# A change to a kernel

A Trainium2 kernel in Tile for eight cores. Each change is traced through the code before it is run; then its result is given, and at the end why.

## The inputs

From the reference program:

~~~python
kernel_name = 'mk_metaformer_d1_conv_nhwc256_08bf8b'
~~~

The reference program's inputs, by name, type and shape, before any split over the cores:

~~~text
x: bfloat16 [8, 64, 64, 256]
L0_conv_mask_h: bfloat16 [8, 64, 64]
L0_conv_mask_w: bfloat16 [8, 64, 64]
L0_conv_Wq: bfloat16 [256, 256]
L0_conv_bq: bfloat16 [256]
L0_conv_Wk: bfloat16 [256, 256]
L0_conv_bk: bfloat16 [256]
L0_conv_Wv: bfloat16 [256, 256]
L0_conv_bv: bfloat16 [256]
L0_conv_Wlepe: bfloat16 [5, 5, 1, 256]
L0_conv_blepe: bfloat16 [256]
L0_conv_Wo: bfloat16 [256, 256]
L0_conv_bo: bfloat16 [256]
L0_ffn_gate_w: bfloat16 [256, 8]
L0_ffn_gate_b: bfloat16 [8]
L0_ffn_w1: bfloat16 [8, 256, 1024]
L0_ffn_b1: bfloat16 [8, 1024]
L0_ffn_w2: bfloat16 [8, 1024, 256]
L0_ffn_b2: bfloat16 [8, 256]
~~~

## The kernel

This version passes the check below. Parts that the changes do not touch are left out, as marked.

~~~python
import numpy as np
import concourse.bass as bass
import concourse.tile as tile
from concourse import mybir
from concourse.ap import dram_disjoint_views
from concourse.libnrt import (
    PhysicalAddress,
    get_dma_mask_from_physical,
    logical_to_physical_core_id,
)
BF = mybir.dt.bfloat16
F32 = mybir.dt.float32
I32 = mybir.dt.int32
U32 = mybir.dt.uint32
ACT = mybir.ActivationFunctionType
ALU = mybir.AluOpType
AX = mybir.AxisListType
ET = mybir.EngineType
PSUM = bass.MemoryType.PSUM
DRAM = bass.MemoryType.DRAM
CAP = 5120.0
NX = (20, 12)
WST = (0, 40)
WX = (40, 24)
NT = (27, 19)
HOLD = 7
SC = 32.0 ** -0.5
def input_shard_spec():
    return {"x": (("core_a", "core_b", "hbm"), None, None, None)}
def kernel(tc, ins, outs):
# ... lines 31 to 54 left out
    with (
        tc.tile_pool(name="const", bufs=1) as cst,
        tc.tile_pool(name="dram", bufs=1, space=DRAM) as dr,
        tc.tile_pool(name="big", bufs=1) as big,
    ):
        ck = cst.tile([128, 684], BF, name="ck")
# ... lines 61 to 66 left out
        HM = ck[:, 680:684]
        ids = cst.tile([128, 36], F32, name="ids")
        iota = cst.tile([128, 128], BF, name="iota")
        lowm = cst.tile([128, 8], F32, name="lowm")
        x1d = [dr.tile([128 * NX[X], 512], BF, name=f"x1d{X}") for X in range(2)]
        fin = [dr.tile([64 * WX[X], 256], BF, name=f"fin{X}") for X in range(2)]
        land = [dr.tile([8, 64 * WX[X], 256], BF, name=f"land{X}") for X in range(2)]
        v1d = dr.tile([64, 64, 264], BF, name="v1d")
        v0d = dr.tile([64, 64, 264], BF, name="v0d")
        od = dr.tile([64, 64, 256], BF, name="od")
        kpd = dr.tile([256, 128], BF, name="kpd")
        vd = dr.tile([256, 16, 289], BF, name="vd")
        ld = dr.tile([128, 32, 256], BF, name="ld")
        KB = 1024
        o = 0
        def at(name, shape, dt, off):
            return big.tile(shape, dt, name=name, offset=off)
# ... lines 84 to 86 left out
        O_QT = O_B6 + 18560
        O_KT = O_QT + 16 * KB
        O_V = O_KT + 16 * KB + 512
        O_B5 = O_V + 16896
        O_B7 = O_B5 + 18560
        O_LE = O_B7 + 32 * KB
        O_END = O_LE + 16 * KB
# ... lines 94 to 97 left out
        V = at("V", [128, 32, 264], BF, O_V)
# ... lines 99 to 102 left out
        WoT = cst.tile([128, 2, 264], BF, name="WoT")
        b2p = cst.tile([128, 2048], BF, name="b2p")
        gw = cst.tile([128, 2, 8], BF, name="gw")
        mT = cst.tile([128, 2, 8, 64], BF, name="mT")
        gsum = cst.tile([128, 8], F32, name="gsum")
        gbb = cst.tile([128, 8], F32, name="gbb")
        b1T = cst.tile([128, 64], F32, name="b1T")
        bT = cst.tile([128, 10], F32, name="bT")
        bkS = cst.tile([128, 2], F32, name="bkS")
        addc = cst.tile([128, 264], F32, name="addc")
        logx = cst.tile([128, 32, 8], F32, name="logx")
        rden = cst.tile([128, 64, 8], F32, name="rden")
        with (
            tc.tile_pool(name="pp1", bufs=2, space=PSUM) as pp,
            tc.tile_pool(name="wk1", bufs=2) as wk1,
            tc.manual_schedule(engines={ET.Pool}),
        ):
            WT = wk1.tile([128, 3, 2, 256], BF, name="WT", bufs=1)
            xts = []
            for g in range(8):
                xt = wk1.tile([128, 4, 256], BF, name="xt", bufs=3)
# ... lines 124 to 132 left out
            br = wk1.tile([10, 128], BF, name="br", bufs=1)
# ... lines 134 to 151 left out
            for wi in range(4):
                wn = wns[wi]
                for kc in range(2):
                    pt = pp.tile([128, 512], BF, name="pt")
# ... lines 156 to 159 left out
            pt = pp.tile([128, 512], BF, name="pt")
# ... lines 161 to 165 left out
            for kc in range(2):
                pt = pp.tile([128, 512], BF, name="pt")
# ... lines 168 to 178 left out
            def ln(g):
# ... lines 180 to 182 left out
                mv = wk1.tile([128, 4, 2], F32, name="mv")
                for i in range(4):
                    st = wk1.tile([128, 6], F32, name="st")
                    nc.vector.bn_stats(st[:], xt[:, i, :])
                    nc.vector.bn_aggr(mv[:, i, :], st[:])
                sd = wk1.tile([128, 4], F32, name="sd")
                nc.vector.tensor_scalar_add(sd[:], mv[:, :, 1], 1e-6)
                nc.scalar.sqrt(sd[:], sd[:])
                rs = wk1.tile([128, 4], F32, name="rs")
# ... lines 192 to 196 left out
                for kc in range(2):
                    pt = pp.tile([128, 512], BF, name="pt")
# ... lines 199 to 201 left out
            def proj(g):
                cs = slice(g * 512, (g + 1) * 512)
                for wi, dst, bias, sc in ((0, qT, bT[:, 0:2], 1.0), (1, kT, bkS[:], SC)):
                    for mc in range(2):
                        pq = pp.tile([128, 512], F32, name="pq", bufs=3)
# ... lines 207 to 209 left out
                for i2 in range(2):
                    pv = pp.tile([128, 512], F32, name="pv")
# ... lines 212 to 218 left out
            def keep_v(g):
                for pr in range(2):
                    nc.sync.dma_start(v0d[8 * g:8 * g + 8].rearrange("(t par) w c -> par w t c", par=2)[pr], V[pr * 64:(pr + 1) * 64, 4 * g:4 * g + 4, :])
# ... lines 222 to 227 left out
            for mc in range(2):
                xv = [xhT[:, kc, :].rearrange("p (h w) -> p h w", w=64) for kc in range(2)]
                for hi in range(4):
                    for w2 in range(2):
                        h0, w0 = (hi + 2) % 4, (2 * w2 + 2) % 4
                        H0, W0 = (1 if hi < 2 else 0), (1 if w2 == 0 else 0)
                        pq = pp.tile([128, 512], F32, name="pq", bufs=3)
# ... lines 235 to 253 left out
            b1n = wk1.tile([64, 128], BF, name="b1n", bufs=1)
            nc.sync.dma_start(b1n[:], ins["L0_ffn_b1"].rearrange("e (f p) -> (e f) p", p=128))
            pt = pp.tile([128, 512], BF, name="pt")
            nc.tensor.transpose(pt[:, 0:64], b1n[:], ident[0:64, 0:64])
            nc.vector.tensor_copy(b1T[:], pt[:, 0:64])
            for ai, nm in enumerate(("mask_w", "mask_h")):
                mn = wk1.tile([128, 4, 2, 64], BF, name="mn")
# ... lines 261 to 263 left out
                pt = pp.tile([128, 512], BF, name="pt")
# ... lines 265 to 272 left out
            for mc in range(2):
                pg = pp.tile([128, 512], F32, name="pv")
# ... lines 275 to 277 left out
            bsum = wk1.tile([128, 2], F32, name="bsum", bufs=1)
            nc.vector.tensor_tensor(bsum[:], bT[:, 4:6], bT[:, 8:10], ALU.add)
            bb = wk1.tile([128, 2, 2, 128], BF, name="bb", bufs=1)
            bh = wk1.tile([128, 2], BF, name="bh", bufs=1)
            bl = wk1.tile([128, 2], BF, name="bl", bufs=1)
# ... lines 283 to 287 left out
            pg = pp.tile([128, 512], F32, name="pv")
# ... lines 289 to 292 left out
            bob = wk1.tile([128, 2, 128], BF, name="bob", bufs=1)
            ones = wk1.tile([128, 128], BF, name="ones", bufs=1)
# ... lines 295 to 297 left out
            pg = pp.tile([128, 512], F32, name="pv")
# ... lines 299 to 301 left out
            pg = pp.tile([128, 512], F32, name="pv")
# ... lines 303 to 309 left out
        with (
            tc.tile_pool(name="pps", bufs=2, space=PSUM) as pps,
            tc.tile_pool(name="ppa", bufs=2, space=PSUM) as ppa,
            tc.tile_pool(name="ppc", bufs=2, space=PSUM) as ppc,
            tc.tile_pool(name="wk2", bufs=2) as wk2,
        ):
            Lb = at("Lb", [128, 32, 256], BF, O_B5)
            def conv(g2):
                pc = ppc.tile([128, 2, 256], F32, name="pc")
# ... lines 319 to 333 left out
            def scores(ai, g, q_, k_):
                P = wk2.tile([128, 4, 512], BF, name="P")
                for r2 in range(2):
                    S = pps.tile([128, 2, 512], F32, name="S")
# ... lines 338 to 354 left out
            def value_tile(ai, t, P, v_, dst):
                tt = t % 4
                A = ppa.tile([128, 264], F32, name="A")
# ... lines 358 to 370 left out
            def row_values(g, P):
                for t in range(4 * g, 4 * g + 4):
                    value_tile(0, t, P, V, V[:, t, :].rearrange("p (n c) -> p n c", c=33)[:, :, 0:32])
                for pr in range(2):
                    nc.sync.dma_start(v1d[8 * g:8 * g + 8].rearrange("(t par) w c -> par w t c", par=2)[pr], V[pr * 64:(pr + 1) * 64, 4 * g:4 * g + 4, :])
            xTs = [at(f"xTg{i}", [128, 2, 512], BF, O_LE + 6144 + 2048 * i) for i in range(2)]
            def gate_in(g):
                xT = xTs[g % 2]
                for kc in range(2):
                    pt = ppc.tile([128, 512], BF, name="pc")
                    for i in range(4):
                        nc.tensor.transpose(pt[:, i * 128:(i + 1) * 128], x2[:, 4 * g + i, kc * 128:(kc + 1) * 128], ident)
                    nc.scalar.copy(xT[:, kc, :], pt[:])
                return xT
            def gate_out(g, xT):
                pl = ppa.tile([128, 4, 8], F32, name="A")
                for i in range(4):
                    for kc in range(2):
                        nc.tensor.matmul(pl[:, i, :], lhsT=xT[:, kc, i * 128:(i + 1) * 128], rhs=gw[:, kc, :], start=(kc == 0), stop=(kc == 1))
                nc.vector.tensor_tensor(logx[:, 4 * g:4 * g + 4, :], pl[:], addc[:, 256:264].unsqueeze(1).to_broadcast([128, 4, 8]), ALU.add)
                for i in range(4):
                    nc.gpsimd.tensor_tensor(x2[:, 4 * g + i, :], x2[:, 4 * g + i, :], addc[:, 0:256], ALU.add)
            qT2 = at("qT2", [128, 2, 4096], BF, O_B1)
            kT2 = at("kT2", [128, 2, 4096], BF, O_B6)
            with tc.manual_schedule(engines={ET.PE, ET.Pool}):
# ... lines 396 to 419 left out
                for c in range(4):
                    ws = slice(c * 16, (c + 1) * 16)
                    for mc in range(2):
                        nc.gpsimd.tensor_copy(
                            kT2[:, mc, c * 1024:(c + 1) * 1024].rearrange("p (w h) -> p w h", h=64),
                            kT[:, mc, :].rearrange("p (h w) -> p w h", w=64)[:, ws, :])
            V2 = at("V2", [128, 32, 264], BF, O_V)
            for c in range(4):
                for pr in range(2):
                    nc.sync.dma_start(V2[pr * 64:(pr + 1) * 64, c * 8:(c + 1) * 8, :], v1d[:].rearrange("h (wp par) c -> par h wp c", par=2)[pr, :, c * 8:(c + 1) * 8, :])
            W1 = at("W1", [128, 8, 2048], BF, O_B7)
            for e in range(8):
                nc.sync.dma_start(W1[:, e, :].rearrange("p (k f) -> p k f", k=2), ins["L0_ffn_w1"][e].rearrange("(k p) f -> p k f", p=128))
            pay = [at("pay0", [128, NX[0], 512], BF, O_QT), at("pay1", [128, NX[1], 512], BF, O_QT + 1024 * NX[0])]
            st8 = wk2
            sm = {}
            def sml(name, shape, dt=F32):
                if name not in sm:
                    sm[name] = cst.tile(shape, dt, name="sm_" + name)
                return sm[name]
            def gate_choice(X):
                n, NTH = NX[X], NT[X]
                s = lambda nm, sh, dt=F32: sml(f"{nm}{X}", sh, dt)
                bce = lambda ap: ap.unsqueeze(2).to_broadcast([128, n, 8])
                bct = lambda ap: ap.unsqueeze(1).to_broadcast([128, n, 8])
                lg, mv = s("lg", [128, n, 8]), s("mv", [128, n, 2])
                rs = s("rs", [128, n])
                tmp = sml("tmp", [128, NX[0], 8])[:, 0:n, :]
                nc.vector.tensor_scalar_add(rs[:], mv[:, :, 1], 1e-5)
                nc.scalar.sqrt(rs[:], rs[:])
                nc.vector.reciprocal(rs[:], rs[:])
                th, x1 = pay[X][:, :, 0:256], pay[X][:, :, 256:512]
                nmr = s("nmr", [128, n])
                nc.vector.scalar_tensor_tensor(nmr[:], mv[:, :, 0], -1.0, rs[:], ALU.mult, ALU.mult)
                nc.vector.tensor_tensor(tmp[:], bce(mv[:, :, 0]), bct(gsum[:]), ALU.mult)
                nc.vector.tensor_tensor(lg[:], lg[:], tmp[:], ALU.subtract)
                nc.vector.tensor_tensor(lg[:], lg[:], bce(rs[:]), ALU.mult)
                nc.vector.tensor_tensor(lg[:], lg[:], bct(gbb[:]), ALU.add)
                mx = s("mx", [128, n])
                nc.vector.tensor_reduce(mx[:], lg[:], AX.X, ALU.max)
                nc.vector.tensor_tensor(lg[:], lg[:], bce(mx[:]), ALU.subtract)
                rev = sml("rev", [128, 8])
                if X == 0:
                    nc.gpsimd.iota(rev[:], pattern=[[-1, 8]], base=8, channel_multiplier=0, allow_small_or_imprecise_dtypes=True)
                nc.vector.tensor_scalar(tmp[:], lg[:], 0.0, None, ALU.is_ge)
                nc.vector.tensor_tensor(tmp[:], tmp[:], bct(rev[:]), ALU.mult)
                nc.vector.tensor_reduce(mx[:], tmp[:], AX.X, ALU.max)
                oh = s("oh", [128, n, 8])
                nc.vector.tensor_tensor(oh[:], tmp[:], bce(mx[:]), ALU.is_equal)
                prb = s("prb", [128, n])
                nc.scalar.activation(tmp[:], lg[:], ACT.Exp)
                nc.vector.tensor_reduce(prb[:], tmp[:], AX.X, ALU.add)
                nc.vector.reciprocal(prb[:], prb[:])
                for t in range(n):
                    nc.scalar.activation(th[:, t, :], x1[:, t, :], ACT.Identity, bias=nmr[:, t:t + 1], scale=rs[:, t:t + 1])
                nc.sync.dma_start(x1d[X][:].rearrange("(p t) c -> p t c", p=128), pay[X][:])
                ohb = s("ohb", [128, n, 8], BF)
                nc.vector.tensor_copy(ohb[:], oh[:])
                a, b = sml("pa", [128, NX[0], 8])[:, 0:n], sml("pb", [128, NX[0], 8])[:, 0:n]
                nc.vector.tensor_copy(a[:], oh[:])
                for k in (1, 2, 4, 8, 16)[:5 - X]:
                    nc.vector.tensor_tensor(b[:, k:, :], a[:, k:, :], a[:, :n - k, :], ALU.add)
                    nc.vector.tensor_copy(b[:, :k, :], a[:, :k, :])
                    a, b = b, a
                pex = s("pex", [128, n, 8], BF)
                nc.vector.tensor_tensor(pex[:], a[:], oh[:], ALU.subtract)
                rt = s("rt", [128, 8], BF)
                nc.vector.tensor_copy(rt[:], a[:, n - 1, :])
                rtb = s("rtb", [128, n, 8], BF)
                nc.vector.tensor_copy(rtb[:], bct(rt[:]))
            def slots(X):
                n, NTH = NX[X], NT[X]
                s = lambda nm, sh, dt=F32: sml(f"{nm}{X}", sh, dt)
                bct = lambda ap: ap.unsqueeze(1).to_broadcast([128, n, 8])
                tmp = sml("tmp", [128, NX[0], 8])[:, 0:n, :]
                rtb, pex, ohb, rt, oh, prb = (sm[f"{k}{X}"] for k in ("rtb", "pex", "ohb", "rt", "oh", "prb"))
                onesb = sm["onesb"]
                pr_ = ppc.tile([128, n, 8], F32, name="pc")
                nc.tensor.matmul(pr_[:], lhsT=M1, rhs=rtb[:], start=True, stop=False)
                nc.tensor.matmul(pr_[:], lhsT=M2, rhs=pex[:], start=False, stop=False)
                nc.tensor.matmul(pr_[:], lhsT=M3, rhs=ohb[:], start=False, stop=True)
                rk = s("rk", [128, n, 8])
                nc.vector.tensor_copy(rk[:], pr_[:])
                pc_ = ppc.tile([128, 8], F32, name="pc")
                nc.tensor.matmul(pc_[:], lhsT=onesb[:], rhs=rt[:], start=True, stop=True)
                cnt = s("cnt", [128, 8])
                nc.vector.tensor_copy(cnt[:], pc_[:])
                ci = s("ci", [128, 8], I32)
                nc.vector.tensor_scalar(tmp[:, 0, :], cnt[:], 127.0, None, ALU.add)
                nc.vector.tensor_copy(ci[:], tmp[:, 0, :])
                nc.vector.tensor_scalar(ci[:], ci[:], 7, None, ALU.arith_shift_right)
                cum = s("cum", [128, 9])
                nc.vector.memset(cum[:], 0.0)
                nc.vector.tensor_copy(cum[:, 1:9], ci[:])
                for e in range(1, 8):
                    nc.vector.tensor_tensor(cum[:, e + 1:e + 2], cum[:, e + 1:e + 2], cum[:, e:e + 1], ALU.add)
                base = s("base", [128, 8])
                nc.vector.tensor_scalar(base[:], cum[:, 0:8], 128.0, None, ALU.mult)
                nc.vector.tensor_tensor(tmp[:], rk[:], bct(base[:]), ALU.add)
                nc.vector.tensor_tensor(tmp[:], tmp[:], oh[:], ALU.mult)
                slf = s("slf", [128, n])
                nc.vector.tensor_reduce(slf[:], tmp[:], AX.X, ALU.add)
                sli, ln = s("sli", [128, n], I32), s("ln", [128, n])
                nc.vector.tensor_copy(sli[:], slf[:])
                lni = s("lni", [128, n], I32)
                nc.vector.tensor_scalar(lni[:], sli[:], 127, None, ALU.bitwise_and)
                nc.vector.tensor_copy(ln[:], lni[:])
                nc.vector.tensor_scalar(sli[:], sli[:], 7, None, ALU.arith_shift_right)
                tj = s("tj", [128, n])
                nc.vector.tensor_copy(tj[:], sli[:])
                io = iota[:, 0:NTH]
                ge = sml("ge", [128, NT[0], 7])[:, 0:NTH]
                nc.vector.tensor_tensor(ge[:], io.unsqueeze(2).to_broadcast([128, NTH, 7]), cum[:, 1:8].unsqueeze(1).to_broadcast([128, NTH, 7]), ALU.is_ge)
                ef = s("ef", [128, NTH])
                nc.vector.tensor_reduce(ef[:], ge[:], AX.X, ALU.add)
                ei = s("ei", [128, NTH], I32)
                nc.vector.tensor_copy(ei[:], ef[:])
                q6 = s("q6", [128, n, 6], BF)
                nc.vector.tensor_copy(q6[:, :, 0:3], ids[:, 32:35].unsqueeze(1).to_broadcast([128, n, 3]))
                nc.vector.tensor_copy(q6[:, :, 3], iota[:, 0:n])
                nc.vector.tensor_copy(q6[:, :, 4], prb[:])
                nc.vector.tensor_tensor(tmp[:, :, 0], prb[:], q6[:, :, 4], ALU.subtract)
                nc.vector.tensor_copy(q6[:, :, 5], tmp[:, :, 0])
            def holders(X):
                n, NTH = NX[X], NT[X]
                s = lambda nm, sh, dt=F32: sml(f"{nm}{X}", sh, dt)
                ln, tj, q6 = (sm[f"{k}{X}"] for k in ("ln", "tj", "q6"))
                pi = ppc.tile([128, NTH, 6], F32, name="pc")
                for t in range(n):
                    o1 = wk2.tile([128, 128], BF, name="o1", bufs=2)
                    (nc.gpsimd if t % 3 == 2 else nc.vector).tensor_scalar(o1[:], iota[:], ln[:, t:t + 1], None, ALU.is_equal)
                    o3 = wk2.tile([128, 32, 6], BF, name="o3", bufs=3)
                    nc.vector.scalar_tensor_tensor(o3[:, 0:NTH, :], iota[:, 0:NTH].unsqueeze(2).to_broadcast([128, NTH, 6]), tj[:, t:t + 1], q6[:, t, :].unsqueeze(1).to_broadcast([128, NTH, 6]), ALU.is_equal, ALU.mult)
                    nc.tensor.matmul(pi[:], lhsT=o1[:], rhs=o3[:, 0:NTH, :], start=(t == 0), stop=(t == n - 1))
                sq = s("sq", [128, NTH, 6])
                nc.vector.tensor_copy(sq[:], pi[:])
                gi, di, ri, pb_ = s("gi", [128, NTH], U32), s("di", [128, NTH], U32), s("ri", [128, NTH]), s("pb_", [128, NTH])
                fa, fb = s("fa", [128, NTH]), s("fb", [128, NTH])
                nc.vector.tensor_scalar(fa[:], sq[:, :, 0], float(n), float(-n), ALU.mult, ALU.add)
                nc.vector.tensor_tensor(fa[:], fa[:], sq[:, :, 3], ALU.add)
                nc.vector.tensor_scalar(fa[:], fa[:], 0.0, None, ALU.max)
                nc.vector.tensor_copy(gi[:], fa[:])
                nc.vector.scalar_tensor_tensor(fb[:], sq[:, :, 3], 2.0, sq[:, :, 2], ALU.mult, ALU.add)
                nc.vector.scalar_tensor_tensor(fa[:], sq[:, :, 1], float(WX[X]), fb[:], ALU.mult, ALU.add)
                nc.vector.tensor_scalar(ri[:], sq[:, :, 0], 0.5, 1e6, ALU.is_lt, ALU.mult)
                nc.vector.tensor_tensor(fa[:], fa[:], ri[:], ALU.add)
                nc.vector.tensor_copy(di[:], fa[:])
                nc.vector.scalar_tensor_tensor(ri[:], sq[:, :, 1], 64.0, fb[:], ALU.mult, ALU.add)
                nc.vector.tensor_scalar(ri[:], ri[:], float(WST[X]), None, ALU.add)
                nc.vector.tensor_tensor(pb_[:], sq[:, :, 4], sq[:, :, 5], ALU.add)
            def col_value(t, P):
                value_tile(1, t, P, V2, V2[:, t, 0:256].rearrange("p (n c) -> p n c", c=32))
            oTs = {}
            oTb = [at(f"oT{i}", [128, 2, 4, 128], BF, O_B5 + 2048 * i) for i in range(2)]
            def project_a(g):
                po = ppc.tile([128, 2, 4, 128], BF, name="pc")
                for tt in range(4):
                    for kc in range(2):
                        nc.tensor.transpose(po[:, kc, tt, :], V2[:, 4 * g + tt, kc * 128:(kc + 1) * 128], ident)
                oT = oTb[g % 2]
                for pair in range(2):
                    w4 = 2 * g + pair
                    for kc in range(2):
                        lsl = lepeT[:, kc, :, :, w4 * 16:(w4 + 1) * 16].rearrange("p ho w h -> p w ho h")
                        v = lambda z: z[:, kc, 2 * pair:2 * pair + 2, :].rearrange("p t (par ho h) -> p (t par) ho h", par=2, ho=4)
                        nc.vector.tensor_tensor(v(oT), v(po), lsl, ALU.add)
                oTs[g] = oT
            def project_pair(g, pair):
                X = 0 if g < 5 else 1
                oT = oTs[g]
                th = 4 * g - WST[X] // 2 + 2 * pair
                py = ppc.tile([128, 2, 256], F32, name="pc")
                for i in range(2):
                    tt = 2 * pair + i
                    nc.tensor.matmul(py[:, i, :], lhsT=ident, rhs=x2[:, 4 * g + tt, :], start=True, stop=False)
                    for kc in range(2):
                        nc.tensor.matmul(py[:, i, :], lhsT=oT[:, kc, tt, :], rhs=WoT[:, kc, 0:256], start=False, stop=(kc == 1))
                nc.scalar.copy(pay[X][:, th:th + 2, 256:512], py[:])
            def project_rest(g):
                X = 0 if g < 5 else 1
                lg, mv = sml(f"lg{X}", [128, NX[X], 8]), sml(f"mv{X}", [128, NX[X], 2])
                oT = oTs[g]
                th = 4 * g - WST[X] // 2
                pl = ppc.tile([128, 4, 8], F32, name="pc")
                for tt in range(4):
                    for kc in range(2):
                        nc.tensor.matmul(pl[:, tt, :], lhsT=oT[:, kc, tt, :], rhs=WoT[:, kc, 256:264], start=(kc == 0), stop=(kc == 1))
                nc.vector.tensor_tensor(lg[:, th:th + 4, :], pl[:], logx[:, 4 * g:4 * g + 4, :], ALU.add)
                st = wk2.tile([128, 4, 6], F32, name="st2")
                for tt in range(4):
                    nc.vector.bn_stats(st[:, tt, :], pay[X][:, th + tt, 256:512])
                for tt in range(4):
                    nc.vector.bn_aggr(mv[:, th + tt, :], st[:, tt, :])
            rchk = at("rchk", [128, 480], F32, O_B5 + 4096)
            onesb = sml("onesb", [128, 128], BF)
            nc.vector.memset(onesb[:], 1.0)
            def denominators(lo, hi, nm):
                c = cst.tile([128, 1], F32, name="bad" + nm)
                r = rden[:, lo:hi, :].rearrange("p t n -> p (t n)")
                w = rchk[:, 0:(hi - lo) * 8]
                nc.vector.tensor_scalar(w, r, 1e-30, 1e20, ALU.max, ALU.min)
                nc.vector.tensor_tensor(w, w, r, ALU.not_equal)
                nc.vector.tensor_reduce(c[:], w, AX.X, ALU.max)
                return c
            def exact(ai):
# ... lines 625 to 630 left out
                PT = t_("PT", [64, 8, 64], BF, 5632)
                vr = t_("vr", [64, 264], BF, 6656)
                ob = t_("ob", [64, 264], BF, 7200)
                mx = t_("mx", [64, 8], F32, 7744)
                nc.sync.dma_start(mk[:], ins["L0_conv_" + ("mask_w", "mask_h")[ai]].rearrange("n q k -> q n k"))
                nc.vector.memset(ob[:], 1.0)
                if ai == 0:
                    loops = (4, 16)
                    qv = qT2[:].rearrange("p k (w j) -> p j k w", j=64)
                    kv = kT2[:].rearrange("p k (w h) -> p h k w", h=64)
                else:
                    loops = (1, 64)
                    qv = qT2[:].rearrange("p k (w ho h4) -> p w k h4 ho", ho=4, h4=16)
                    kv = kT2[:].rearrange("p k (w h) -> p w k h", h=64)
                with tc.For_i(0, loops[0]) as lo:
                    with tc.For_i(0, loops[1]) as li:
                        if ai == 0:
                            jq, jk = lo * 16 + li, li * 4 + lo
                            nc.vector.tensor_copy(qs[:], qv[:, bass.ds(jq, 1)].rearrange("p o k w -> p (o k) w"))
                            nc.sync.dma_start(vr[:], v0d[bass.ds(jk, 1)].rearrange("o w c -> (o w) c"))
                        else:
                            jk = li
                            for kc in range(2):
# ... lines 654 to 658 left out
                        S = pps.tile([128, 2, 512], F32, name="S")
# ... lines 660 to 668 left out
                        pt = ppc.tile([128, 8, 64], BF, name="pc")
# ... lines 670 to 672 left out
                        A = ppa.tile([128, 264], F32, name="A")
# ... lines 674 to 681 left out
            def redo():
                exact(0)
                exact(1)
                for pr in range(2):
                    for ho in range(4):
                        p0 = pr * 64 + ho * 16
                        nc.sync.dma_start(V2[p0:p0 + 16, :, 0:256], od[:].rearrange("(wp par) (h4 ho) c -> par ho h4 wp c", par=2, ho=4)[pr, ho])
                for g in range(8):
                    project_a(g)
                    project_pair(g, 0)
                    project_pair(g, 1)
                    project_rest(g)
            every = cst.tile([128, 8, 8], F32, name="every")
            def count_tokens():
                cnt = cst.tile([128, 8], F32, name="cnt")
                nc.vector.tensor_tensor(cnt[:], sm["cnt0"][:], sm["cnt1"][:], ALU.add)
                with tc.collective(replica_groups=[list(range(8))], shared_outs=[every[:]], sems=1) as cc:
                    (recv,) = cc.sems
                    inc = cc.remote_dma_broadcast_einops(every[:], cnt[:], remote_sem=recv, repeat="R p f -> S p R f")
                    cc.wait_inc(recv, inc, acquire=[every[:]])
            scl = []
            def cut_rows():
                prev = cst.tile([128, 8], F32, name="prev")
                ev = cst.tile([128, 8, 8], F32, name="ev")
                nc.vector.tensor_tensor(ev[:], every[:], lowm[:].unsqueeze(2).to_broadcast([128, 8, 8]), ALU.mult)
                nc.vector.tensor_reduce(prev[:], ev[:].rearrange("p r e -> p e r"), AX.X, ALU.add)
                ext = ppc.tile([128, 2, 8], F32, name="pc")
                nc.tensor.matmul(ext[:, 0, :], lhsT=M1, rhs=sm["rt1"][:], start=True, stop=True)
                nc.tensor.matmul(ext[:, 1, :], lhsT=M1, rhs=sm["rt0"][:], start=True, stop=False)
                nc.tensor.matmul(ext[:, 1, :], lhsT=M2, rhs=sm["rt0"][:], start=False, stop=True)
                cutp = cst.tile([128, 2, 8], F32, name="cutp")
                for X in range(2):
                    off = cst.tile([128, 8], F32, name=f"off{X}")
                    nc.vector.tensor_tensor(off[:], ext[:, X, :], prev[:], ALU.add)
                    rk, oh = sm[f"rk{X}"], sm[f"oh{X}"]
                    nc.vector.tensor_tensor(rk[:], rk[:], off[:].unsqueeze(1).to_broadcast([128, NX[X], 8]), ALU.add)
                    nc.vector.tensor_scalar(rk[:], rk[:], CAP, None, ALU.is_lt)
                    nc.vector.tensor_tensor(rk[:], rk[:], oh[:], ALU.mult)
                    rid1 = cst.tile([128, NX[X]], F32, name=f"rid1{X}")
                    nc.vector.tensor_scalar(rid1[:], ids[:, WST[X] // 2:WST[X] // 2 + NX[X]], 1.0, None, ALU.add)
                    nc.vector.tensor_tensor(rk[:], rk[:], rid1[:].unsqueeze(2).to_broadcast([128, NX[X], 8]), ALU.mult)
                    nc.vector.tensor_reduce(cutp[:, X, :], rk[:].rearrange("p t e -> p e t"), AX.X, ALU.max)
                cut = cst.tile([128, 8], F32, name="cut")
                nc.vector.tensor_tensor(cut[:], cutp[:, 0, :], cutp[:, 1, :], ALU.max)
                cuta = cst.tile([128, 8], F32, name="cuta")
                sm["cuta"] = cuta
                nc.gpsimd.partition_all_reduce(cuta[:], cut[:], channels=128, reduce_op=bass.bass_isa.ReduceOp.max)
            def capacity():
                cuta = sm["cuta"]
                for X in range(2):
                    NTH = NT[X]
                    ct = cst.tile([128, NTH], F32, name=f"cutt{X}")
                    eq = sml("eq", [128, NT[0], 8])[:, 0:NTH]
                    i8 = sml("i8", [128, 8])
                    if X == 0:
                        nc.gpsimd.iota(i8[:], pattern=[[1, 8]], base=0, channel_multiplier=0, allow_small_or_imprecise_dtypes=True)
                    nc.vector.tensor_tensor(eq[:], sm[f"ef{X}"][:].unsqueeze(2).to_broadcast([128, NTH, 8]), i8[:].unsqueeze(1).to_broadcast([128, NTH, 8]), ALU.is_equal)
                    nc.vector.tensor_tensor(eq[:], eq[:], cuta[:].unsqueeze(1).to_broadcast([128, NTH, 8]), ALU.mult)
                    nc.vector.tensor_reduce(ct[:], eq[:], AX.X, ALU.add)
                    nc.vector.tensor_tensor(ct[:], sm[f"ri{X}"][:], ct[:], ALU.is_lt)
                    nc.vector.tensor_tensor(ct[:], ct[:], sm[f"pb_{X}"][:], ALU.mult)
                    scl.append(ct)
            w1ss = [at(f"w1s{i}", [128, 2048], BF, (O_QT, O_QT + 4096, O_QT + 8192, O_LE + 10240, O_V + 12800)[i]) for i in range(5)]
            hTs = [at(f"hT{i}", [128, 8, 128], BF, O_QT + 12288 + 2048 * i) for i in range(3)]
            yhs = [at(f"yh{i}", [128, 256], F32, O_B5 + 1024 * i) for i in range(HOLD)]
            xfts = [at(f"xft{i}", [128, 512], BF, (O_B5 + 1024 * (HOLD + i)) if i < 10 else (O_V + 3584 + 1024 * (i - 10))) for i in range(19)]
            xft1 = [at(f"xg{i}", [128, 512], BF, (O_X2 + 1024 * i) if i < 16 else (O_V + 512 + 1024 * (i - 16))) for i in range(NT[1])]
            nc.sync.dma_start(b2p[0:1, :], ins["L0_ffn_b2"].rearrange("(o e) d -> o (e d)", o=1))
            W2all = at("W2all", [128, 8 * 2048], BF, O_B1)
            for e in range(8):
                nc.sync.dma_start(W2all[:, e * 2048:(e + 1) * 2048].rearrange("p (k d) -> p k d", k=8), ins["L0_ffn_w2"][e].rearrange("(k p) d -> p k d", p=128))
            maps = [{l: logical_to_physical_core_id(l, n4, trn_type="TRN2") for l in range(128)} for n4 in (0, 1)]
            groups = [list(range(8))]
            def after_rows(i_, X):
                for z in scat[X]:
                    tc.add_manual_dep(i_.ins, z.ins.name, mybir.DependencyInfo(mybir.DependencyClass.Sync, mybir.DependencyReason.DATA), reason="rows of every tile")
            def send(cc, X):
                arr = cc.sems[X]
                for arm in tc.SwitchCoreId([ET.Pool]):
# ... lines 761 to 764 left out
                    if r:
                        pa = PhysicalAddress.from_phys(root, node_id=arm.node_id_4)
                        rd_ = cc.remote_dma(land[X][r].rearrange("(p a) c -> p (a c)", p=128), fin[X][:].rearrange("(p a) c -> p (a c)", p=128), remote_sem=arr, pid=pa.pnc, routing_id=pa.rid, dma_engine_mask=get_dma_mask_from_physical(me, root))
                        after_rows(rd_, X)
                    else:
                        if X == 0:
                            cc.wait_entry_barrier(synchronizes=[land[0][:], land[1][:]])
# ... lines 772 to 775 left out
            def flush(X):
                with tc.If(pid == 0):
                    for r2 in range(8):
                        src = land[X][r2] if r2 else fin[X][:]
                        od = nc.sync.dma_start(out[r2, :, WST[X]:WST[X] + WX[X], :].rearrange("h w c -> h (w c)"), src.rearrange("(h w) c -> h (w c)", w=WX[X]))
                        if r2 == 0:
                            after_rows(od, X)
            scat = [[], []]
            frs = [at(f"fr{i}", [128, 256], BF, O_LE + 512 * i) for i in range(20)]
            tiles = [(0, t) for t in range(NT[0])] + [(1, t) for t in range(NT[1])]
            st_ = {}
            def gather(X, t, xt):
                nc.gpsimd.indirect_dma_start(out=xt[:], out_offset=None, in_=x1d[X][:], in_offset=bass.IndirectOffsetOnAxis(ap=sm[f"gi{X}"][:, t:t + 1], axis=0))
            def rows(k):
                X, t = tiles[k]
                return xfts[k % 19] if X == 0 else xft1[t]
            def pre(k):
                X, t = tiles[k]
                e_ = nc.values_load(sm[f"ei{X}"][0:1, t:t + 1], engines=[ET.PE, ET.Pool if X else ET.SP, ET.DVE], min_val=0, max_val=7)
                xt = rows(k)
                if X == 0:
                    gather(0, t, xt)
                w1s = w1ss[k % 5]
                if X == 0:
                    nc.sync.dma_start(w1s[:], W1[:, bass.ds(e_, 1), :].rearrange("p o f -> p (o f)"))
                else:
                    nc.gpsimd.tensor_copy(w1s[:].bitcast(F32), W1[:].rearrange("p e f -> p (e f)").bitcast(F32)[:, bass.ds(e_ * 1024, 1024)])
                b1s = wk2.tile([128, 8], F32, name="b1s", bufs=3)
                nc.vector.tensor_copy(b1s[:], b1T[:, bass.ds(e_ * 8, 8)])
                pt = ppc.tile([128, 2, 128], BF, name="pc")
                for kc in range(2):
                    nc.tensor.transpose(pt[:, kc, :], xt[:, kc * 128:(kc + 1) * 128], ident)
                xT = wk2.tile([128, 2, 128], BF, name="xTf", bufs=3)
                nc.vector.tensor_copy(xT[:], pt[:])
                st_[k] = [e_, xt, w1s, b1s, xT]
            def hid(k):
                e_, xt, w1s, b1s, xT = st_[k]
                hT = hTs[k % 3]
                na = 6 if k < 10 else 4
                ph = pps.tile([128, 2, 512], F32, name="S")
                phv = ph[:].rearrange("p b (f t) -> p (b f) t", f=4)
                for f in range(8):
                    for kc in range(2):
                        nc.tensor.matmul(phv[:, f, :], lhsT=w1s[:, kc * 1024 + f * 128:kc * 1024 + (f + 1) * 128], rhs=xT[:, kc, :], start=(kc == 0), stop=(kc == 1))
                for f in range(8):
                    if f < na:
                        nc.scalar.activation(hT[:, f, :], phv[:, f, :], ACT.Relu, bias=b1s[:, f:f + 1])
                    else:
                        nc.vector.tensor_scalar(hT[:, f, :], phv[:, f, :], b1s[:, f:f + 1], 0.0, ALU.add, ALU.max)
            def outp(k):
                X, t = tiles[k]
                e_, xt = st_[k][:2]
                hT = hTs[k % 3]
                py = ppa.tile([128, 256], F32, name="A")
                nc.tensor.matmul(py[:], lhsT=row0, rhs=b2p[:, bass.ds(e_ * 256, 256)], start=True, stop=False)
                for f in range(8):
                    nc.tensor.matmul(py[:], lhsT=hT[:, f, :], rhs=W2all[:, bass.ds(e_ * 2048 + f * 256, 256)], start=False, stop=(f == 7))
                if k < HOLD:
                    nc.scalar.copy(yhs[k][:], py[:])
                else:
                    last(k, py)
            def last(k, y):
                X, t = tiles[k]
                xt = st_[k][1]
                fr = frs[k % 20]
                nc.vector.scalar_tensor_tensor(fr[:], y[:], scl[X][:, t:t + 1], xt[:, 256:512], ALU.mult, ALU.add, accum_out=acc[:, k:k + 1])
                sc_ = nc.gpsimd.indirect_dma_start(out=fin[X][:], out_offset=bass.IndirectOffsetOnAxis(ap=sm[f"di{X}"][:, t:t + 1], axis=0), in_=fr[:], in_offset=None, bounds_check=64 * WX[X] - 1, oob_is_err=False)
                if scat[X]:
                    tc.declare_no_dep(sc_.ins, group=f"scat{X}", reason="rows of different tiles differ")
                tc.add_to_no_dep_group(f"scat{X}", sc_.ins)
                scat[X].append(sc_)
            def step(k):
                if k + 2 < len(tiles):
                    pre(k + 2)
                if k + 1 < len(tiles):
                    hid(k + 1)
                outp(k)
            acc = cst.tile([128, NT[0] + NT[1]], F32, name="acc")
            def finite(X):
                a0, a1 = X * NT[0], X * NT[0] + NT[X]
                d = cst.tile([128, NT[X]], F32, name=f"fd{X}")
                c = cst.tile([128, 1], F32, name=f"fc{X}")
                cb = cst.tile([128, 1], BF, name=f"fb{X}")
                ci = cst.tile([128, 1], I32, name=f"fi{X}")
                nc.vector.tensor_tensor(d[:], acc[:, a0:a1], acc[:, a0:a1], ALU.subtract)
                nc.vector.tensor_scalar(d[:], d[:], 0.0, None, ALU.not_equal)
                nc.vector.tensor_reduce(c[:], d[:], AX.X, ALU.max)
                nc.vector.tensor_copy(cb[:], c[:])
                pf = ppa.tile([128, 1], F32, name="A")
                nc.tensor.matmul(pf[:], lhsT=onesb[:], rhs=cb[:], start=True, stop=True)
                nc.vector.tensor_copy(ci[:], pf[:])
                nf = nc.values_load(ci[0:1, 0:1], min_val=0, max_val=128)
                with tc.If(nf > 0):
                    mend(X)
            def mend(X):
# ... lines 871 to 878 left out
                with tc.For_i(0, NT[X]) as t:
# ... lines 880 to 884 left out
                    nc.vector.tensor_copy(w1s[:], W1[:].rearrange("p e f -> p (e f)")[:, bass.ds(e_ * 2048, 2048)])
                    nc.vector.tensor_copy(b1s[:], b1T[:, bass.ds(e_ * 8, 8)])
                    pt = ppc.tile([128, 2, 128], BF, name="pc")
                    for kc in range(2):
                        nc.tensor.transpose(pt[:, kc, :], xt[:, kc * 128:(kc + 1) * 128], ident)
                    nc.vector.tensor_copy(xT[:], pt[:])
                    ph = pps.tile([128, 2, 512], F32, name="S")
                    phv = ph[:].rearrange("p b (f t) -> p (b f) t", f=4)
                    for f in range(8):
                        for kc in range(2):
                            nc.tensor.matmul(phv[:, f, :], lhsT=w1s[:, kc * 1024 + f * 128:kc * 1024 + (f + 1) * 128], rhs=xT[:, kc, :], start=(kc == 0), stop=(kc == 1))
                        nc.vector.tensor_scalar(hT[:, f, :], phv[:, f, :], b1s[:, f:f + 1], 0.0, ALU.add, ALU.max)
                    py = ppa.tile([128, 256], F32, name="A")
                    nc.tensor.matmul(py[:], lhsT=row0, rhs=b2p[:, bass.ds(e_ * 256, 256)], start=True, stop=False)
                    for f in range(8):
                        nc.tensor.matmul(py[:], lhsT=hT[:, f, :], rhs=W2all[:, bass.ds(e_ * 2048 + f * 256, 256)], start=False, stop=(f == 7))
                    nc.vector.tensor_scalar(z[:], py[:], sc[:], None, ALU.mult)
                    nc.vector.memset(zz[:], 0.0)
                    nc.vector.tensor_tensor(mk[:], z[:], z[:], ALU.is_equal)
                    nc.vector.copy_predicated(zz[:], mk[:], z[:])
                    nc.vector.tensor_scalar(mk[:], zz[:], 3.4028235e38, None, ALU.is_gt)
                    nc.vector.copy_predicated(zz[:], mk[:], big_[:, 0, :])
                    nc.vector.tensor_scalar(mk[:], zz[:], -3.4028235e38, None, ALU.is_lt)
                    nc.vector.copy_predicated(zz[:], mk[:], big_[:, 1, :])
                    nc.vector.tensor_tensor(fr[:], zz[:], xt[:, 256:512], ALU.add)
                    nc.gpsimd.indirect_dma_start(out=fin[X][:], out_offset=bass.IndirectOffsetOnAxis(ap=di[:], axis=0), in_=fr[:], in_offset=None, bounds_check=64 * WX[X] - 1, oob_is_err=False)
            MAN = {ET.PE, ET.DVE, ET.Activation}
            with tc.manual_schedule(engines=MAN):
                P = [scores(1, 0, qT2, kT2)]
                for g in range(8):
                    if g < 7:
                        P.append(scores(1, g + 1, qT2, kT2))
                    if g == 7:
                        bad0 = denominators(0, 60, "0")
                    for tt in range(4):
                        col_value(4 * g + tt, P[g])
                        if g > 1 and tt % 2:
                            project_pair(g - 2, tt // 2)
                    if g:
                        project_a(g - 1)
                    if g > 1:
                        project_rest(g - 2)
                bad1 = denominators(60, 64, "1")
                badb = cst.tile([128, 1], BF, name="badb")
                nc.vector.tensor_tensor(badb[:], bad0[:], bad1[:], ALU.max)
                project_pair(6, 0)
                pbad = ppa.tile([128, 1], F32, name="A")
                nc.tensor.matmul(pbad[:], lhsT=onesb[:], rhs=badb[:], start=True, stop=True)
                badi = cst.tile([128, 1], I32, name="badi")
                nc.vector.tensor_copy(badi[:], pbad[:])
                project_pair(6, 1)
                project_a(7)
                project_rest(6)
                project_pair(7, 0)
                project_pair(7, 1)
                project_rest(7)
                nbad = nc.values_load(badi[0:1, 0:1], min_val=0, max_val=128)
                with tc.If(nbad > 0):
                    redo()
                gate_choice(0)
                slots(0)
                gate_choice(1)
                holders(0)
                pre(0)
                pre(1)
                hid(0)
                slots(1)
                step(0)
            count_tokens()
            with tc.manual_schedule(engines=MAN):
                step(1)
                holders(1)
                step(2)
                step(3)
                cut_rows()
                step(4)
                step(5)
                capacity()
                step(6)
                for k in range(HOLD):
                    last(k, yhs[k])
                for k in range(HOLD, NT[0] - 4):
                    step(k)
                    if k >= HOLD + 1 and k - HOLD - 1 < NT[1]:
                        gather(1, k - HOLD - 1, xft1[k - HOLD - 1])
                for t in range(NT[0] - 5 - HOLD, NT[1]):
                    gather(1, t, xft1[t])
                for k in range(NT[0] - 4, NT[0] + 2):
                    step(k)
            finite(0)
            with tc.collective(replica_groups=groups, shared_outs=[land[0][:], land[1][:]], sems=2) as cc:
                send(cc, 0)
                with tc.manual_schedule(engines=MAN):
                    for k in range(NT[0] + 2, NT[0] + 12):
                        step(k)
                flush(0)
                with tc.manual_schedule(engines=MAN):
                    for k in range(NT[0] + 12, NT[0] + NT[1]):
                        step(k)
                finite(1)
# ... lines 985 to 987 left out
~~~

## The check

Each version is built for the chip and then run in the instruction-level simulator with its race detector on. The run must end, and the outputs must be finite and agree with the reference within bounds. A version can fail by a data race, a semaphore race, a deadlock, NaN or inf, wrong values, a read of memory that it has not written, or a refusal by the build. The simulator fills memory that was never written with NaN and refuses most reads of bytes that still belong to an earlier tile. Tile gives a tile its slot at its first write; tiles of one tag take their slots in the order in which the code first writes them, while other ready work may be reordered; a deadlock over slots is found when the kernel is built.

## Change 1, to the kernel above

~~~diff
--- before.py
+++ after.py
@@ -445,12 +445,6 @@
                 lg, mv = s("lg", [128, n, 8]), s("mv", [128, n, 2])
                 rs = s("rs", [128, n])
                 tmp = sml("tmp", [128, NX[0], 8])[:, 0:n, :]
-                nc.vector.tensor_scalar_add(rs[:], mv[:, :, 1], 1e-5)
-                nc.scalar.sqrt(rs[:], rs[:])
-                nc.vector.reciprocal(rs[:], rs[:])
-                th, x1 = pay[X][:, :, 0:256], pay[X][:, :, 256:512]
-                nmr = s("nmr", [128, n])
-                nc.vector.scalar_tensor_tensor(nmr[:], mv[:, :, 0], -1.0, rs[:], ALU.mult, ALU.mult)
                 nc.vector.tensor_tensor(tmp[:], bce(mv[:, :, 0]), bct(gsum[:]), ALU.mult)
                 nc.vector.tensor_tensor(lg[:], lg[:], tmp[:], ALU.subtract)
                 nc.vector.tensor_tensor(lg[:], lg[:], bce(rs[:]), ALU.mult)
@@ -470,9 +464,6 @@
                 nc.scalar.activation(tmp[:], lg[:], ACT.Exp)
                 nc.vector.tensor_reduce(prb[:], tmp[:], AX.X, ALU.add)
                 nc.vector.reciprocal(prb[:], prb[:])
-                for t in range(n):
-                    nc.scalar.activation(th[:, t, :], x1[:, t, :], ACT.Identity, bias=nmr[:, t:t + 1], scale=rs[:, t:t + 1])
-                nc.sync.dma_start(x1d[X][:].rearrange("(p t) c -> p t c", p=128), pay[X][:])
                 ohb = s("ohb", [128, n, 8], BF)
                 nc.vector.tensor_copy(ohb[:], oh[:])
                 a, b = sml("pa", [128, NX[0], 8])[:, 0:n], sml("pb", [128, NX[0], 8])[:, 0:n]
@@ -546,8 +537,8 @@
                 ln, tj, q6 = (sm[f"{k}{X}"] for k in ("ln", "tj", "q6"))
                 pi = ppc.tile([128, NTH, 6], F32, name="pc")
                 for t in range(n):
-                    o1 = wk2.tile([128, 128], BF, name="o1", bufs=2)
-                    (nc.gpsimd if t % 3 == 2 else nc.vector).tensor_scalar(o1[:], iota[:], ln[:, t:t + 1], None, ALU.is_equal)
+                    o1 = wk2.tile([128, 128], BF, name="o1", bufs=4)
+                    (nc.gpsimd if t % 2 else nc.vector).tensor_scalar(o1[:], iota[:], ln[:, t:t + 1], None, ALU.is_equal)
                     o3 = wk2.tile([128, 32, 6], BF, name="o3", bufs=3)
                     nc.vector.scalar_tensor_tensor(o3[:, 0:NTH, :], iota[:, 0:NTH].unsqueeze(2).to_broadcast([128, NTH, 6]), tj[:, t:t + 1], q6[:, t, :].unsqueeze(1).to_broadcast([128, NTH, 6]), ALU.is_equal, ALU.mult)
                     nc.tensor.matmul(pi[:], lhsT=o1[:], rhs=o3[:, 0:NTH, :], start=(t == 0), stop=(t == n - 1))
@@ -610,6 +601,13 @@
                     nc.vector.bn_stats(st[:, tt, :], pay[X][:, th + tt, 256:512])
                 for tt in range(4):
                     nc.vector.bn_aggr(mv[:, th + tt, :], st[:, tt, :])
+                rs, nmr = sml(f"rs{X}", [128, NX[X]]), sml(f"nmr{X}", [128, NX[X]])
+                gs = slice(th, th + 4)
+                nc.gpsimd.tensor_scalar(rs[:, gs], mv[:, gs, 1], 1e-5, -0.5, ALU.add, ALU.pow)
+                nc.vector.scalar_tensor_tensor(nmr[:, gs], mv[:, gs, 0], -1.0, rs[:, gs], ALU.mult, ALU.mult)
+                for t in range(th, th + 4):
+                    nc.scalar.activation(pay[X][:, t, 0:256], pay[X][:, t, 256:512], ACT.Identity, bias=nmr[:, t:t + 1], scale=rs[:, t:t + 1])
+                nc.sync.dma_start(x1d[X][:].rearrange("(p t) c -> p t c", p=128)[:, gs], pay[X][:, gs])
             rchk = at("rchk", [128, 480], F32, O_B5 + 4096)
             onesb = sml("onesb", [128, 128], BF)
             nc.vector.memset(onesb[:], 1.0)
@@ -725,7 +723,7 @@
                 nc.vector.tensor_tensor(cut[:], cutp[:, 0, :], cutp[:, 1, :], ALU.max)
                 cuta = cst.tile([128, 8], F32, name="cuta")
                 sm["cuta"] = cuta
-                nc.gpsimd.partition_all_reduce(cuta[:], cut[:], channels=128, reduce_op=bass.bass_isa.ReduceOp.max)
+                sm["ar"] = nc.gpsimd.partition_all_reduce(cuta[:], cut[:], channels=128, reduce_op=bass.bass_isa.ReduceOp.max)
             def capacity():
                 cuta = sm["cuta"]
                 for X in range(2):
@@ -793,7 +791,7 @@
                 X, t = tiles[k]
                 e_ = nc.values_load(sm[f"ei{X}"][0:1, t:t + 1], engines=[ET.PE, ET.Pool if X else ET.SP, ET.DVE], min_val=0, max_val=7)
                 xt = rows(k)
-                if X == 0:
+                if X == 0 and t > 18:
                     gather(0, t, xt)
                 w1s = w1ss[k % 5]
                 if X == 0:
@@ -922,8 +920,12 @@
                             project_pair(g - 2, tt // 2)
                     if g:
                         project_a(g - 1)
+                    if g == 7:
+                        slots(0)
                     if g > 1:
                         project_rest(g - 2)
+                    if g == 6:
+                        gate_choice(0)
                 bad1 = denominators(60, 64, "1")
                 badb = cst.tile([128, 1], BF, name="badb")
                 nc.vector.tensor_tensor(badb[:], bad0[:], bad1[:], ALU.max)
@@ -937,14 +939,17 @@
                 project_rest(6)
                 project_pair(7, 0)
                 project_pair(7, 1)
+                holders(0)
                 project_rest(7)
                 nbad = nc.values_load(badi[0:1, 0:1], min_val=0, max_val=128)
                 with tc.If(nbad > 0):
                     redo()
-                gate_choice(0)
-                slots(0)
+                    gate_choice(0)
+                    slots(0)
+                    holders(0)
+                for t in range(19):
+                    gather(0, t, xfts[t])
                 gate_choice(1)
-                holders(0)
                 pre(0)
                 pre(1)
                 hid(0)
@@ -965,10 +970,9 @@
                     last(k, yhs[k])
                 for k in range(HOLD, NT[0] - 4):
                     step(k)
-                    if k >= HOLD + 1 and k - HOLD - 1 < NT[1]:
-                        gather(1, k - HOLD - 1, xft1[k - HOLD - 1])
-                for t in range(NT[0] - 5 - HOLD, NT[1]):
-                    gather(1, t, xft1[t])
+                with tc.issue_after(sm["ar"].ins):
+                    for t in range(NT[1]):
+                        gather(1, t, xft1[t])
                 for k in range(NT[0] - 4, NT[0] + 2):
                     step(k)
             finite(0)
~~~

### Trace

**Step 1, the hunks in order.**
- `gate_choice`: loses the `rs`/`nmr` arithmetic, the normalising activations into `pay[X][:, :, 0:256]` and the one DMA to `x1d[X]`. It still reads `rs`.
- `holders`: `o1` goes from 2 to 4 bufs, and Pool builds odd `t` instead of `t % 3 == 2`.
- `project_rest`: gains a Pool `tensor_scalar` with `ALU.pow`, the DVE `nmr`, four activations and a DMA of four tiles to `x1d[X]`.
- `cut_rows`: stores the all-reduce instruction as `sm["ar"]`.
- `pre`: gathers only for X=0, `t > 18`.
- Main loop: `gate_choice(0)` at g=6 and `slots(0)` at g=7. `holders(0)` precedes `project_rest(7)`, all three repeat after `redo()`, and 19 gathers follow the `If`.
- Gathers of X=1: one batch under `issue_after`.

**Step 2, are all of `lg0`, `mv0`, `rs0` written before `gate_choice(0)`?** `project_rest(g)` has X=0 for g<5 and `th = 4 * g`, so g=0 writes columns 0–3, g=2 writes 8–11 and g=4 writes 16–19. At loop index 6, `if g > 1: project_rest(g - 2)` runs g=4, and the next line calls `gate_choice(0)`. All 20 columns exist. For X=1, `th = 4 * g - 20` gives 0, 4, 8 for g=5, 6, 7, twelve columns, and `gate_choice(1)` comes after g=7.

Names agree: `sml(f"rs{X}", [128, NX[X]])` is the tile that `s("rs", [128, n])` returns. `nmr`, `th` and `x1` have no remaining reader in `gate_choice`.

**Step 3, is the new normalisation correct and legal?** Per group it is `(mv[:, gs, 1] + 1e-5) ** -0.5`, equal to the removed sqrt and reciprocal. Both operands are fp32 SBUF, which Pool may access. The Trainium skill does not say whether Pool's `tensor_scalar` takes pow, so a little build risk stays.

The chain crosses DVE (`bn_aggr`), Pool (`rs`), DVE (`nmr`), ACT, then SP. Each is a traced tile access, so Tile supplies the waits. The variance is nonnegative, so the pow gives a finite value.

**Step 4, does `x1d` receive the same rows?** The old DMA wrote `x1d[X][:].rearrange("(p t) c -> p t c", p=128)` from all of `pay[X]`. The new one takes `[:, gs]` on both sides, shape [128, 4, 512], and the groups cover 0–19 and 0–11 exactly once. Columns 256:512 come from `project_pair(g, 0)` and `(g, 1)`. For g=6 both precede `project_rest(6)`; for g=7 both precede `project_rest(7)`; inside the loop both are issued at odd `tt` first. Columns 0:256 come from the four activations. No unwritten byte is sent.

**Step 5, can early `slots(0)` or `holders(0)` read something missing?** `slots(0)` takes `rtb0`, `pex0`, `ohb0`, `rt0`, `oh0`, `prb0`, made at index 6; it runs at index 7. `sm["onesb"]` is set by `sml("onesb", ...)` and its memset before the loop. `holders(0)` reads `ln0`, `tj0`, `q60` from `slots(0)`. Shared `tmp`, `pa`, `pb`, `ge` are used by X=0 first and by `gate_choice(1)` or `slots(1)` later, in DVE program order, with traced dependencies for ACT's Exp.

**Step 6, can the PSUM tag "pc" (2 slots) or `o1` block?** At index 7 the order is `py` twice (`project_pair(5, ...)`), `po` (`project_a(6)`), `pr_`, `pc_`, then `pl` (`project_rest(5)`). Every tile's consumer is traced before the second tile after it, and PE, DVE and ACT keep that order. For example, `pc_` has its reader `nc.vector.tensor_copy(cnt[:], pc_[:])` before `pl` is written.

In `holders(0)`, `pi` keeps one slot for 20 matmuls and no other "pc" tile is allocated in the loop. It needs 27·6·4 = 648 bytes, under a 2 KiB bank. `o1`: t=0 DVE slot 0, t=1 Pool slot 1, t=4 reuses slot 0 after matmul 0, t=19 Pool slot 3. `o3` at t=3 waits for matmul 0, which needs `o1` and `o3` of t=0. No cycle. Growth is 2·256 = 512 bytes per partition; the total cannot be formed.

**Step 7, does the repair branch start from stale state?** `gate_choice` changes `lg0` in place, so a second call could subtract twice. `redo()` runs `project_rest(g)` for g=0–7, and its `tensor_tensor(lg[:, th:th + 4, :], pl[:], logx...)` overwrites every column, so the repeat starts fresh. `mv`, `rs`, `pay` and `x1d` are rewritten too. `gate_choice(0)`, `slots(0)` and `holders(0)` then renew `gi0` and `di0`. `lg1` is first altered by `gate_choice(1)`, after the `If`. All X=0 `sml` tiles were written before the `If`, so the branch being skipped leaves none unwritten. No indirect DMA uses the speculative `gi0`.

**Step 8, do 19 gathers overwrite live bytes?** `xfts` 0–9 cover O_B5+7168 to +17408. In O_B5, `oTb` ends at +4096 and `rchk` at 4096+1920 = 6016, so those are clear; `Lb` (16384 bytes) is an earlier tile. `xfts` 10–18 cover O_V+3584 to +12800, inside `V2`. The last `V2` reads are `project_a(7)` and those in `redo()`, both before the gathers in code, and a tile's release depends on all its accessors. `w1ss[4]` begins at O_V+12800, just past.

`yhs` ends at O_B5+7168, just before. `exact`'s scratch definitions are partly left out. `w1ss` and `hTs` reuse O_QT up to +18432, inside `pay[0]`. They wait for the last `x1d[0]` DMA's read of `pay[0]`, traced earlier.

**Step 9, is each gather done once and before its use?** Tiles 0–18 gather before `pre(0)`; tiles 19–26 inside `pre`. `pre(19)` is in `step(17)` and rewrites `xfts[0]`, whose last reader `last(0, ...)` ran after `step(6)`. `pre(26)` in `step(24)` rewrites `xfts[7]`, last read in `step(7)`.

For X=1, all 19 are traced after `step(22)`. The first consumer is `pre(27)` in `step(25)`. `gi1` comes from `holders(1)` after `step(1)`. Targets are `xft1` 0–15 over `x2` and 16–18 at O_V+512 to +3584, clear of `xfts[10]`. `x2` is last read in `project_pair(7, 1)` or `redo()`.

**Step 10, can `issue_after` form a cycle?** `sm["ar"]` is set in `cut_rows()`, called after `step(3)`, before the batch. The all-reduce depends on `cut`, not on any X=1 gather, so the Pool edge points forward. Whether `partition_all_reduce` returns an object with `.ins` is not printed; other Pool calls such as `sc_` do. Nothing iterates over `sm`.

**Step 11, are gathers ordered after the `x1d` writes?** Two DMAs are not ordered by queue, as the Trainium skill's DMA page says; a completion semaphore is needed. `gather` reads `in_=x1d[X][:]`, the whole tile, so it overlaps every group's write, and Tile makes it wait for each, including those in the branch.

**Step 12, weighing.** No fault was found. The riskiest new access is the early gather into `xfts` over `V2`, closed by its place after `redo()` and by the tile release. The remaining doubts are Pool's pow and the return value behind `sm["ar"].ins`, both build matters. The forecast is a pass.

Verdict before the run: it passes the check (chance of passing: 80 in 100).

### Result

The version was refused by the build.

~~~text
AssertionError: tensor_scalar on nc.gpsimd: op0=add and op1=pow must each be one of bypass, add, subtract, mult, max, min, is_equal, is_gt, is_ge, is_le, is_lt, the Pool engine's TENSOR_SCALAR op set (neuron-cc: NCC_IXCG966 "Instruction engine check failed (Pool)"; a bit-vector op pair is a Vector-engine-only form there, NCC_IBIR766). not_equal and the bit-vector ops run on nc.vector.tensor_scalar; divide, pow, mod and abs_max on neither engine's tensor_scalar
~~~

## Trying a fix

The build refuses a `tensor_scalar` on `nc.gpsimd` with `op0=add` and `op1=pow`. Change 1 added exactly that pair in `project_rest`: `nc.gpsimd.tensor_scalar(rs[:, gs], mv[:, gs, 1], 1e-5, -0.5, ALU.add, ALU.pow)`. Step 3 left it as a doubt and forecast a pass. `add` is in the Pool engine's set and `pow` is not, and the message says that neither engine's `tensor_scalar` takes `pow`, so a move of the line to `nc.vector` would be refused too. A repair has to supply the same reciprocal root for the four columns `gs`. The add, `nc.scalar.sqrt` and `nc.vector.reciprocal` that the change removed from `gate_choice` do so per group, in the one place where `nmr` and the activations need it. No other printed line uses `ALU.pow`.

~~~diff
--- before.py
+++ after.py
@@ -604,5 +604,7 @@
                 rs, nmr = sml(f"rs{X}", [128, NX[X]]), sml(f"nmr{X}", [128, NX[X]])
                 gs = slice(th, th + 4)
-                nc.gpsimd.tensor_scalar(rs[:, gs], mv[:, gs, 1], 1e-5, -0.5, ALU.add, ALU.pow)
+                nc.vector.tensor_scalar_add(rs[:, gs], mv[:, gs, 1], 1e-5)
+                nc.scalar.sqrt(rs[:, gs], rs[:, gs])
+                nc.vector.reciprocal(rs[:, gs], rs[:, gs])
                 nc.vector.scalar_tensor_tensor(nmr[:, gs], mv[:, gs, 0], -1.0, rs[:, gs], ALU.mult, ALU.mult)
                 for t in range(th, th + 4):
~~~

All three instructions stood in the passing kernel on whole `rs` tiles, so only the slice is new. DVE, ACT and DVE follow one another in the written order, before `nmr` and the activations, so no cycle arises. No tile is added. What the refusal may have hidden remains: the 512 bytes more of `o1`, the `.ins` of the value that `partition_all_reduce` returns, and the early gathers over `V2`. These weigh more than the patch itself. Chance of passing: 77 in 100.

The patched version passed the check.

The patched version builds and passes, so the refusal is gone and the early gathers and `sm["ar"].ins` hold in the check; it was not run on a chip. The patch cures the fault for the check. It gives up the single Pool instruction: each group now takes two on DVE and one `sqrt` on ACT. The text before the patch says that step 3 "forecast a pass"; step 12 and the verdict did.

## Why change 1 failed

Each engine's `tensor_scalar` accepts only its own set of ALU ops, and the build tests both ops of the instruction. The message is the source of this rule. Before the change the lines were safe because the root was taken by `nc.scalar.sqrt` and `nc.vector.reciprocal`, and Pool's `tensor_scalar` in `holders` used only `ALU.is_equal`.

On a chip. The build refuses this version, so no program exists and nothing reaches a chip.

The trace in hindsight. Step 3 went wrong. It checked that the operands are fp32 in SBUF, left the legality of the op open and still priced it as "a little build risk". The printed code gave a warning: no other printed line uses `ALU.pow` on any engine, and the passing kernel took the root in other instructions. That suggests the refusal but does not prove it; the op list itself appears only in the message.

Step 12 named the right place among its "remaining doubts" and still forecast a pass. Step 10's doubt about `sm["ar"].ins` is settled, since the patched version keeps that line and builds. Steps 7 to 9 describe data flow that the refused version never reached. The pass of the patched version bears out the early gathers of steps 8 and 9. For step 7 it shows that the repair branch builds, but the result does not say whether `nbad > 0` ever held.

To carry over. When a change puts a new ALU op into a `tensor_scalar`, on Pool or on DVE, check both of its ops against that engine's `tensor_scalar` set as well as the operand's memory and dtype. An op that no other line of the kernel uses on any engine deserves a large share of the forecast.
